# A change to a kernel

A Trainium2 kernel in raw Bass. Each change is traced through the code before it is run; then its result is given, and at the end why.

## The kernel

This version passes the check below. Parts that the changes do not touch are left out, as marked.

~~~python
import concourse.bass as bass
from concourse import mybir
from contextlib import ExitStack
def rwkv_time_mix_then_routed_moe(
    nc: bass.Bass,
    x_d: bass.AP,
    wkT_d: bass.AP,
    wvT_d: bass.AP,
    wrT_d: bass.AP,
    woT_d: bass.AP,
    cols_d: bass.AP,
    router_d: bass.AP,
# ... lines 13 to 17 left out
):
# ... lines 19 to 21 left out
    AXX = mybir.AxisListType.X
    P = 128
    T, C = x_d.shape
    E = router_d.shape[1]
    F = b1_d.shape[1]
    K = 2
    NT = T // P
    CT = 4
    CW = CT * P
    NC = T // CW
    NF = F // P
    WE = 3 * F
    NS = K * T // P + E - 1
    NSP = NS + NS % 2
    KN = K * NT
    EPS = 1e-5
    NEG = -1e38
    NB3 = E * C // P
# ... lines 40 to 42 left out
    bias_d = nc.dram_tensor("bias_rows", (3, 2, E * F), f32, kind="Internal").ap()
    with ExitStack() as ctx:
        def sb(name, shape, dt=f32):
            return ctx.enter_context(nc.sbuf_tensor(name, shape, dt))
        def sem(name):
            return ctx.enter_context(nc.semaphore(name))
        ident = sb("ident", [P, P])
        ones = sb("ones", [P, P])
        before = sb("before", [P, P])
        iota_f = sb("iota_f", [P, P])
        pair_id = sb("pair_id", [P, KN])
        sel_tmp = sb("sel_tmp", [P, P])
        sel = [sb(f"sel{i}", [P, P], f32r) for i in range(3)]
        cols = sb("cols", [C, 5])
        omix = sb("omix", [C, 3])
        wdec = sb("wdec", [C, 1])
        wdec_row = sb("wdec_row", [C, CW])
        wT = sb("wT", [C, 4, C])
        wcur = sb("wcur", [C, 3, C])
        wprev = sb("wprev", [C, 3, C])
        router = sb("router", [C, E])
        w_raw = sb("w_raw", [P, 2, WE])
        w_two = sb("w_two", [P, E * 2 * WE], f32r)
        b_raw = sb("b_raw", [P, 3, E * F // P])
        b_hi = sb("b_hi", [P, 3, E * F // P], f32r)
        b_lo = sb("b_lo", [P, 3, E * F // P], f32r)
        xs = sb("xs", [P, NT, C])
        stats = sb("stats", [P, 2 * NT, 6])
        mv = sb("mv", [P, 2 * NT, 2])
        vare = sb("vare", [P, 2 * NT])
        lnv = sb("lnv", [P, 2 * NT])
# ... lines 74 to 80 stand in the diff
        sca_i = sb("sca_i", [P, NSP], i32)
        gat_now = sb("gat_now", [P, 2], i32)
        sca_now = sb("sca_now", [P, 2], i32)
        psum = [ctx.enter_context(nc.psum_tensor(f"bank{i}", [P, 512], f32)) for i in range(8)]
        consts_ready = sem("consts_ready")
        pool_step = sem("pool_step")
        cols_in, proj_in, router_in, bias_in = sem("cols_in"), sem("proj_in"), sem("router_in"), sem("bias_in")
        x_in = [sem(f"x_in{c}") for c in range(NC)]
        wdec_exp, mix_ready, wscaled = sem("wdec_exp"), sem("mix_ready"), sem("wscaled")
        w_in = [sem("w_in0"), sem("w_in1")]
        whi_ready, wlo_ready = sem("whi_ready"), sem("wlo_ready")
        bhi_ready, blo_ready, bias_out, bias_back, bias_zero, bias_pad = (
            sem("bhi_ready"), sem("blo_ready"), sem("bias_out"), sem("bias_back"), sem("bias_zero"), sem("bias_pad"))
# ... lines 94 to 106 stand in the diff
            sem("n_ready"), sem("q1_ready"), sem("q_ready"))
# ... lines 108 to 115 stand in the diff
        gat_ready, sca_ready, pool_passed = sem("gat_ready"), sem("sca_ready"), sem("pool_passed")
        idx_ready, offs_ready = sem("idx_ready"), sem("offs_ready")
        rows_in = [sem("rows_in0"), sem("rows_in1")]
        rowsT_psum, xh_ready, xl_ready = sem("rowsT_psum"), sem("xh_ready"), sem("xl_ready")
        h1_psum, h2_psum, silu_ready, hid_ready = sem("h1_psum"), sem("h2_psum"), sem("silu_ready"), sem("hid_ready")
        hidT_psum, hh_ready, hl_ready = sem("hidT_psum"), sem("hh_ready"), sem("hl_ready")
        y_psum, y_ready = sem("y_psum"), sem("y_ready")
        y_out = [sem("y_out0"), sem("y_out1")]
        z_in = [sem(f"z_in{c}") for c in range(NC)]
        mixed, out_ready, out_stored = sem("mixed"), sem("out_ready"), sem("out_stored")
        def sp(name, shape, dt=f32):
            return phase.enter_context(nc.sbuf_tensor(name, shape, dt))
        with ExitStack() as phase:
            xn = sp("xn", [P, 2, CT, C])
# ... lines 130 to 142 stand in the diff
        late = ctx.enter_context(ExitStack())
        phase = late
        bias = sp("bias", [P, E * F], f32r)
        with ExitStack() as phase:
# ... lines 147 to 149 left out
            pr = sp("pr", [P, NT, E])
            cand = sp("cand", [P, NT, E])
            desc = sp("desc", [P, E])
            oh = [sp(f"oh{k}", [P, NT, E]) for k in range(K)]
            mask = sp("mask", [P, E, NT])
            tot = sp("tot", [P, E, NT])
            keep = sp("keep", [P, E, NT])
            incl = sp("incl", [P, E, NT])
            pos = sp("pos", [P, E, NT])
            tcount = sp("tcount", [P, E, NT])
# ... lines 160 to 162 left out
            red = sp("red", [P, NT])
# ... lines 164 to 174 left out
        with ExitStack() as phase:
# ... lines 176 to 179 left out
            hid = sp("hid", [P, 2, F])
            hh = sp("hh", [P, 2, F], f32r)
            hl = sp("hl", [P, 2, F], f32r)
# ... lines 183 to 193 stand in the diff
                    raw[:, 2 * F:].rearrange("p (b c) -> p b c", c=C))
        def split_blocks(e):
            at = e * 2 * WE
            up = w_two[:, at:at + 4 * F].rearrange("p (b h f) -> p h b f", h=2, f=F)
            down = w_two[:, at + 4 * F:at + 2 * WE].rearrange("p (b h c) -> p h b c", h=2, c=C)
            return (up[:, 0], up[:, 1]), (down[:, 0], down[:, 1])
        @block.sync
        def _(sp):
            sp.dma_start(cols[:], cols_d).then_inc(cols_in, 16)
            for c in range(NC):
                sp.dma_start(tiles(xs, c), x_d.rearrange("(n p) c -> p n c", p=P)[:, c * CT:(c + 1) * CT])\
                  .then_inc(x_in[c], 16)
                if c == 0:
                    for i, w in enumerate((wkT_d, wvT_d, wrT_d, woT_d)):
                        sp.dma_start(wT[:, i], w).then_inc(proj_in, 16)
            sp.dma_start(router[:], router_d).then_inc(router_in, 16)
            sp.dma_start(b_raw[:, 0], b1_d.rearrange("e (q f) -> (e q) f", q=P // E)).then_inc(bias_in, 16)
            sp.dma_start(b_raw[:, 1], b2_d.rearrange("e (q f) -> (e q) f", q=P // E)).then_inc(bias_in, 16)
            sp.dma_start(b_raw[:, 2, 0:NB3], b3_d.rearrange("e (q h) -> (e q) h", q=P // E))\
              .then_inc(bias_in, 16)
            for e in range(E):
                if e >= 2:
                    sp.wait_ge(wlo_ready, e - 1)
                sp.dma_start(w_raw[:, e % 2], wexp_d[:, e]).then_inc(w_in[e % 2], 16)
                if e == 1:
                    sp.wait_ge(bhi_ready, 1)
                    sp.wait_ge(blo_ready, 1)
                    for h, b in enumerate((b_hi, b_lo)):
                        part = b[:].bitcast(f32)
                        sp.dma_start(bias_d[0:2, h].rearrange("b (p f) -> p b f", p=P), part[:, 0:2]).then_inc(bias_out, 16)
                        sp.dma_start(bias_d[2, h, 0:E * C].rearrange("(p f) -> p f", p=P), part[:, 2, 0:NB3])\
                          .then_inc(bias_out, 16)
# ... lines 226 to 232 stand in the diff
            sp.wait_ge(bias_zero, 1)
            sp.dma_start(bias[0:6, :].bitcast(f32), bias_d.rearrange("b h f -> (b h) f"))\
              .then_inc(bias_back, 16)
            sp.wait_ge(y_out[0], 16 * ((NS + 1) // 2))
            sp.wait_ge(y_out[1], 16 * (NS // 2))
            for c in range(NC):
                for k in range(K):
                    sp.dma_start(zrow[:, k, c * CT:(c + 1) * CT],
                                 z_d[k * T + c * CW:k * T + (c + 1) * CW].rearrange("(n p) c -> p n c", p=P))\
                      .then_inc(z_in[c], 16)
            for c in range(NC):
                sp.wait_ge(out_ready, c + 1)
                sp.dma_start(out_d.rearrange("(n p) c -> p n c", p=P)[:, c * CT:(c + 1) * CT], tiles(xs, c))\
                  .then_inc(out_stored, 16)
            sp.wait_ge(out_stored, 16 * NC)
        @block.gpsimd
        def _(pool):
            g = nc.gpsimd
            g.memset(ident[:], 0.0).then_inc(pool_step, 1)
            g.memset(ones[:], 1.0).then_inc(pool_step, 1)
            pool.wait_ge(pool_step, 2)
            g.affine_select(out=ident[:], in_=ident[:], compare_op=ALU.not_equal, fill=1.0, base=0,
                            pattern=[[-1, P]], channel_multiplier=1).then_inc(pool_step, 1)
            g.affine_select(out=before[:], in_=ones[:], compare_op=ALU.is_gt, fill=0.0, base=0,
# ... lines 257 to 262 left out
            g.memset(xnT[:, 0:1], 0.0).then_inc(xnT_pad, 1)
            g.memset(mst[:, 0:1], NEG).then_inc(state_pad, 1)
            g.memset(num[:, 0:1], 0.0).then_inc(state_pad, 1)
            g.memset(den[:, 0:1], 0.0).then_inc(state_pad, 1)
            n = 6
            for i in range(3):
                g.affine_select(out=sel_tmp[:], in_=ones[:], compare_op=ALU.is_ge, fill=0.0, base=-2 * i,
# ... lines 270 to 273 left out
                                pattern=[[0, P]], channel_multiplier=-1).then_inc(pool_step, 1)
                n += 1
                pool.wait_ge(pool_step, n)
# ... lines 277 to 307 stand in the diff
                    pool.sem_inc(pool_passed, 1)
                g.tensor_copy(gat_now[:, p:p + 1], gat_i[:, bass.ds(j, 1)]).then_inc(gat_ready, 1)
                pool.wait_ge(gat_ready, j + 1)
# ... lines 311 to 326 left out
            for c in range(NC):
                pool.wait_ge(xn2_out[c], 16)
# ... lines 329 to 339 left out
        def _(act):
            a = nc.scalar
            act.preload_act_table_set("natural_log_exp_and_others")
            act.wait_ge(cols_in, 16)
            a.activation(wdec[:], cols[:, 0:1], ACT.Exp).then_inc(wdec_exp, 1)
# ... lines 345 to 409 stand in the diff
                if not first:
                    act.wait_ge(h2_psum, j - 1)
                a.activation(xh[:, p], pe_rows[:, 0:P], ACT.Copy).then_inc(xh_ready, 1)
# ... lines 413 to 417 left out
            def hid_hi(j, p, first=False):
# ... lines 419 to 421 left out
                a.activation(hh[:, p], pe_hT[p][:], ACT.Copy).then_inc(hh_ready, 1)
# ... lines 423 to 440 left out
            hid_hi(NS - 2, (NS - 2) % 2)
            hid_hi(NS - 1, (NS - 1) % 2)
# ... lines 443 to 458 stand in the diff
                v.tensor_tensor(nwt[:, s], nwt[:, s], vare[:, s], ALU.mult).then_inc(newton, 1)
                dve.wait_ge(newton, 3 * n - 1)
# ... lines 461 to 466 stand in the diff
            v.tensor_scalar(wdec[:], wdec[:], -1.0, None, ALU.mult).then_inc(mix_ready, 1)
            v.memset(wdec_row[:], 0.0).then_inc(mix_ready, 1)
            dve.wait_ge(mix_ready, 3)
            v.tensor_scalar(wdec_row[:], wdec_row[:], wdec[:, 0:1], None, ALU.add).then_inc(mix_ready, 1)
            dve.wait_ge(proj_in, 64)
            for i in range(3):
# ... lines 473 to 557 stand in the diff
                ins.then_inc(route, 1)
# ... lines 559 to 567 stand in the diff
            step(v.memset(keep[:, :, 0:1], 0.0))
            dve.wait_ge(exp_ready, 1)
            step(v.tensor_reduce(red[:], pr[:], AXX, ALU.add))
            step(v.reciprocal(red[:], red[:]))
            step(v.tensor_tensor(pr[:], pr[:], over_e(red[:]), ALU.mult))
            for k in range(K):
                step(v.tensor_reduce(gates[:, k], pr[:], AXX, ALU.max))
                step(v.tensor_tensor(cand[:], pr[:], over_e(gates[:, k]), ALU.is_equal))
                step(v.tensor_tensor(cand[:], cand[:], desc[:].unsqueeze(1).broadcast_to([P, NT, E]), ALU.mult))
                step(v.tensor_reduce(red[:], cand[:], AXX, ALU.max))
                step(v.tensor_tensor(oh[k][:], cand[:], over_e(red[:]), ALU.is_equal))
                if k == 0:
                    step(v.scalar_tensor_tensor(pr[:], oh[0][:], -2.0, pr[:], ALU.mult, ALU.add))
            v.tensor_tensor(mask[:], oh[0][:].rearrange("p n e -> p e n"), oh[1][:].rearrange("p n e -> p e n"),
# ... lines 582 to 588 stand in the diff
            step(v.tensor_tensor(pos[:].rearrange(flat), ps_T2[:, 0:E * NT], pos[:].rearrange(flat), ALU.add))
            step(v.tensor_scalar(tcount[:], iota_f[:, 0:NT].unsqueeze(1).broadcast_to([P, E, NT]), float(P), None,
                                 ALU.mult))
            step(v.tensor_tensor(tcount[:], incl[:, :, NT - 1:NT].broadcast_to([P, E, NT]), tcount[:], ALU.is_gt))
            step(v.tensor_reduce(ntile[:], tcount[:], AXX, ALU.add))
            step(v.tensor_tensor_scan(tend[:], ones[:, 0:E], ntile[:], 0.0, ALU.mult, ALU.add))
            step(v.tensor_tensor(tbase[:], tend[:], ntile[:], ALU.subtract))
            step(v.scalar_tensor_tensor(pos[:], tbase[:].unsqueeze(2).broadcast_to([P, E, NT]), float(P), pos[:],
                                        ALU.mult, ALU.add))
            for k in range(K):
                step(v.tensor_tensor(cand[:], oh[k][:], pos[:].rearrange("p e n -> p n e"), ALU.mult))
                step(v.tensor_reduce(slot[:, k * NT:(k + 1) * NT], cand[:], AXX, ALU.add))
            step(v.tensor_copy(slot_i[:], slot[:]))
            step(v.tensor_scalar(lo_i[:], slot_i[:], P - 1, None, ALU.bitwise_and))
            step(v.tensor_scalar(hi_i[:], slot_i[:], P.bit_length() - 1, None, ALU.logical_shift_right))
            step(v.tensor_copy(lo_f[:], lo_i[:]))
            step(v.tensor_copy(hi_f[:], hi_i[:]))
            step(v.tensor_tensor(hi_oh[:], iota_f[:, 0:NSP].unsqueeze(1).broadcast_to([P, KN, NSP]),
                                 hi_f[:].unsqueeze(2).broadcast_to([P, KN, NSP]), ALU.is_equal))
            v.tensor_tensor(hi_id[:], hi_oh[:], pair_id[:].unsqueeze(2).broadcast_to([P, KN, NSP]), ALU.mult)\
# ... lines 609 to 629 left out
            def hidden(j, p, first=False):
# ... lines 631 to 634 left out
                v.tensor_tensor(hid[:, p], silu[:, p], pe_h2[p][:], ALU.mult).then_inc(hid_ready, 1)
            def hid_lo(j, p):
                dve.wait_ge(hh_ready, j + 1)
                v.tensor_tensor(hl[:, p], pe_hT[p][:], hh[:, p].bitcast(f32), ALU.subtract).then_inc(hl_ready, 1)
# ... lines 639 to 672 left out
            for c in range(NC):
                dve.wait_ge(z_in[c], 16 * K)
                for k in range(K):
                    for t in range(c * CT, (c + 1) * CT):
                        last = v.scalar_tensor_tensor(xs[:, t], zrow[:, k, t], gates[:, k, t:t + 1], xs[:, t],
                                                      ALU.mult, ALU.add)
                        last.then_inc(mixed, 1)
                    if k == 0:
                        dve.wait_ge(mixed, 2 * CT * c + CT)
                dve.wait_ge(mixed, 2 * CT * (c + 1))
                v.sem_inc(out_ready, 1)
        @block.tensor
# ... lines 685 to 712 stand in the diff
                    for t in range(CT):
# ... lines 714 to 736 stand in the diff
            for kn in range(KN):
                if kn % (KN // 4) == 0:
                    pe.wait_ge(onehot_lo, kn // (KN // 4) + 1)
                last = m.matmul(ps_L[:, 256:256 + NSP], onehot[:, kn], hi_id[:, kn], start=kn == 0, stop=kn == KN - 1)
            last.then_inc(idx_psum, 1)
            def expert_of(j):
                _, (e,) = nc.values_load_multi_w_load_instructions(
# ... lines 744 to 746 left out
            def rows_T(j, p, landed, first=False):
# ... lines 748 to 750 left out
                m.transpose(pe_rows[:, 0:P], rows[:, p], ident[:]).then_inc(rowsT_psum, 1)
            def up(j, p, first=False):
                e = expert_of(j)
                pe.wait_ge(xl_ready, j + 1)
                for h, (bank, done, free) in enumerate(((pe_h1, h1_psum, silu_ready), (pe_h2, h2_psum, hid_ready))):
                    if not first:
                        pe.wait_ge(free, j - 1)
                    hi, lo = (w_two[:, bass.ds(e * (2 * WE) + (2 * h + i) * F, F)] for i in range(2))
# ... lines 759 to 761 left out
                    m.matmul(bank[p][:], xl[:, p], hi, start=False, stop=True)\
                     .then_inc(done, 1)
            def hid_T(j, p, first=False):
# ... lines 765 to 767 left out
                for f in range(NF):
                    last = m.transpose(pe_hT[p][:, f * P:(f + 1) * P], hid[:, p, f * P:(f + 1) * P], ident[:])
                last.then_inc(hidT_psum, 1)
            def down(j, p, first=False):
# ... lines 772 to 775 left out
                for f in range(NF):
                    part = slice(f * P, (f + 1) * P)
# ... lines 778 to 780 left out
                last = m.matmul(pe_y[:, 0:C], sel[2][:], bias[:, bass.ds(e * C, C)], start=False, stop=True)
                last.then_inc(y_psum, 1)
            pe.wait_ge(offs_ready, 1)
            pe.wait_ge(whi_ready, E)
            pe.wait_ge(wlo_ready, E)
# ... lines 786 to 812 left out
def kernel(**inputs):
# ... lines 814 to 817 left out
    B, T, C = a["L0_attn_x"].shape
    E, H, F = a["L0_ffn_w1"].shape
    P = 128
# ... lines 821 to 845 left out
~~~

## The check

Each version is built for the chip and then run in the instruction-level simulator with its race detector on. The run must end, and the outputs must be finite and agree with the reference within bounds. A version can fail by a data race, a semaphore race, a deadlock, NaN or inf, wrong values, a read of memory that it has not written, or a refusal by the build. The simulator fills memory that was never written with NaN and refuses most reads of bytes that still belong to an earlier tile. The race detector takes semaphore waits and drains, with what follows from them, as order. Queue order serves between TensorE's matmuls and transposes, except in the row-tile case below; on another engine it does not order a compute instruction's write after an earlier compute instruction's read, whatever the distance. It also counts as data races, when nothing orders them, two engines on one PSUM bank and 32-partition quadrant, reads included; two matmuls from different row tiles of one tiling mode into one bank and quadrant; and two Pool instructions in which different Q7 cores both read or both write the same 16 partitions, the cores being counted from each operand's start partition. A wait on an engine's compute instruction covers its earlier compute instructions. Most reads of SBUF or PSUM bytes last written under another tensor's name are refused, padding included.

## Change 1, to the kernel above

~~~diff
--- before.py
+++ after.py
@@ -74,7 +74,7 @@
         rstd0 = sb("rstd0", [P, 2 * NT])
         nwt = sb("nwt", [P, 2 * NT])
         rstd = sb("rstd", [P, 2 * NT])
-        lg = sb("lg", [P, NT, E])
+        nmr = sb("nmr", [P, 2 * NT])
         gates = sb("gates", [P, K, NT])
         te_i = sb("te_i", [1, NSP], i32)
         gat_i = sb("gat_i", [P, NSP], i32)
@@ -94,13 +94,12 @@
         stats_ready, aggr_ready, vare_ready, lnv_ready, rstd0_ready, newton, rstd_ready = (
             sem("stats_ready"), sem("aggr_ready"), sem("vare_ready"), sem("lnv_ready"),
             sem("rstd0_ready"), sem("newton"), sem("rstd_ready"))
+        nmr_ready, qsum_ready = sem("nmr_ready"), sem("qsum_ready")
         xn_ready, xnT_psum, xnT_ready, xnT_pad = sem("xn_ready"), sem("xnT_psum"), sem("xnT_ready"), sem("xnT_pad")
         k_psum, v_psum, r_psum = sem("k_psum"), sem("v_psum"), sem("r_psum")
-        k_ready, v_ready, absr, expr, lnsig = sem("k_ready"), sem("v_ready"), sem("absr"), sem("expr"), sem("lnsig")
-        logsig_ready = sem("logsig_ready")
-        state_pad, m_ready, a_ready, b_ready, d_ready, dmin_ready, dmax_ready = (
-            sem("state_pad"), sem("m_ready"), sem("a_ready"), sem("b_ready"), sem("d_ready"),
-            sem("dmin_ready"), sem("dmax_ready"))
+        k_ready, v_ready, absr, er_ready = sem("k_ready"), sem("v_ready"), sem("absr"), sem("er_ready")
+        state_pad, m_ready, a_ready, b_ready, d_ready = (
+            sem("state_pad"), sem("m_ready"), sem("a_ready"), sem("b_ready"), sem("d_ready"))
         ea_ready, eb_ready, e1_ready, e2_ready = sem("ea_ready"), sem("eb_ready"), sem("e1_ready"), sem("e2_ready")
         pv_ready, num_ready, den_ready, n1_ready, n2_ready, n_ready, q1_ready, q_ready = (
             sem("pv_ready"), sem("num_ready"), sem("den_ready"), sem("n1_ready"), sem("n2_ready"),
@@ -108,8 +107,7 @@
         lnq_ready, scale_log, scale_ready, rwkv_ready = (
             sem("lnq_ready"), sem("scale_log"), sem("scale_ready"), sem("rwkv_ready"))
         o_psum, x2_ready, xn2_ready, xn2_out = sem("o_psum"), sem("x2_ready"), sem("xn2_ready"), [sem(f"xn2_out{c}") for c in range(NC)]
-        xn2T_psum, xn2T_ready, logits_psum, logits_ready = (
-            sem("xn2T_psum"), sem("xn2T_ready"), sem("logits_psum"), sem("logits_ready"))
+        xn2T_psum, xn2T_ready, logits_psum = sem("xn2T_psum"), sem("xn2T_ready"), sem("logits_psum")
         route, exp_ready, mask_ready, rank_psum, slot_ready, onehot_lo, onehot_hi, idx_psum = (
             sem("route"), sem("exp_ready"), sem("mask_ready"), sem("rank_psum"), sem("slot_ready"),
             sem("onehot_lo"), sem("onehot_hi"), sem("idx_psum"))
@@ -130,13 +128,12 @@
             xnT = sp("xnT", [C, 1 + T])
             kk = sp("kk", [C, 2, CW])
             vv = sp("vv", [C, 2, CW])
-            logsig = sp("logsig", [C, 2, CW])
-            rtmp = sp("rtmp", [C, CW])
+            er = sp("er", [C, 2, CW])
             mst = sp("mst", [C, 1 + T])
             num = sp("num", [C, 1 + T])
             den = sp("den", [C, 1 + T])
             ea, eb, e1, e2 = (sp(n, [C, CW]) for n in ("ea", "eb", "e1", "e2"))
-            pv, n1, q1, dd = (sp(n, [C, CW]) for n in ("pv", "n1", "q1", "dd"))
+            pv, n1, n2, q1, dd = (sp(n, [C, CW]) for n in ("pv", "n1", "n2", "q1", "dd"))
             rwkv = sp("rwkv", [C, CW])
             xn2 = sp("xn2", [P, 2, CT, C])
             xn2T = sp("xn2T", [C, CW])
@@ -183,11 +180,18 @@
             yrow = sp("yrow", [P, 2, C])
             zrow = sp("zrow", [P, K, NT, C])
         block = ctx.enter_context(nc.Block())
-        ps_T, ps_K, ps_V, ps_R, ps_O, ps_T2, ps_L, ps_X = psum
+        ps_T, ps_K, ps_V, ps_O, ps_T2, ps_L = psum[0:6]
+        ps_R = psum[6:8]
         pe_rows, pe_y = psum[0], psum[7]
         pe_h1, pe_h2, pe_hT = psum[1:3], psum[3:5], psum[5:7]
         def tiles(buf, c):
             return buf[:, c * CT:(c + 1) * CT]
+        def ln_tiles(g):
+            if g < 2:
+                return slice(CT, NT) if g else slice(0, CT)
+            return slice(NT + (g - 2) * CT, NT + (g - 1) * CT)
+        def ln_count(g):
+            return ln_tiles(g).stop
         def raw_blocks(e):
             raw = w_raw[:, e % 2]
             return (raw[:, 0:2 * F].rearrange("p (b f) -> p b f", f=F),
@@ -226,7 +230,7 @@
                         sp.dma_start(bias_d[2, h, E * C:].rearrange("(p f) -> p f", p=P), part[:, 2, NB3:])\
                           .then_inc(bias_out, 16)
             for c in range(NC):
-                sp.wait_ge(xn2_ready, CT * (c + 1))
+                sp.wait_ge(xn2_ready, c + 1)
                 sp.dma_start(xn2_d.rearrange("(n p) c -> p n c", p=P)[:, c * CT:(c + 1) * CT], xn2[:, c % 2])\
                   .then_inc(xn2_out[c], 16)
             sp.wait_ge(bias_out, 96)
@@ -277,31 +281,29 @@
             g.engine_nop().then_inc(consts_ready, 1)
             pool.wait_ge(bhi_ready, 1)
             g.tensor_tensor(b_lo[:], b_raw[:], b_hi[:].bitcast(f32), ALU.subtract).then_inc(blo_ready, 1)
-            for i in range(NC + 2):
-                c = i
-                if c < NC:
-                    pool.wait_ge(rstd_ready, 1 + 2 * max(c - 2, 0) + min(c, 2))
-                    if c >= 2:
-                        pool.wait_ge(xnT_psum, c - 1)
-                    for t in range(c * CT, (c + 1) * CT):
-                        g.tensor_scalar(xn[:, c % 2, t % CT], xs[:, t], mv[:, t, 0:1], rstd[:, t:t + 1],
-                                        ALU.subtract, ALU.mult).then_inc(xn_ready, 1)
-                c = i - 1
-                if 0 <= c < NC:
-                    t0 = c * CW
-                    pool.wait_ge(m_ready, c + 1)
-                    pool.wait_ge(k_ready, c + 1)
-                    if c:
-                        pool.wait_ge(den_ready, c)
-                    g.tensor_tensor(eb[:], kk[:, c % 2], mst[:, 1 + t0:1 + t0 + CW], ALU.subtract)\
-                     .then_inc(b_ready, 1)
-                    for e in range(2 * c, 2 * c + 2):
-                        pool.wait_ge(whi_ready, e + 1)
-                        for whole, (hi, lo) in zip(raw_blocks(e), split_blocks(e)):
-                            last = g.tensor_tensor(lo, whole, hi.bitcast(f32), ALU.subtract)
-                        last.then_inc(wlo_ready, 1)
+            def weights_lo(e):
+                pool.wait_ge(whi_ready, e + 1)
+                for whole, (hi, lo) in zip(raw_blocks(e), split_blocks(e)):
+                    last = g.tensor_tensor(lo, whole, hi.bitcast(f32), ALU.subtract)
+                last.then_inc(wlo_ready, 1)
+            def key_exponent(c):
+                pool.wait_ge(m_ready, c + 1)
+                g.tensor_tensor(eb[:], kk[:, c % 2], mst[:, 1 + c * CW:1 + (c + 1) * CW], ALU.subtract)\
+                 .then_inc(b_ready, 1)
+                pool.wait_ge(eb_ready, c + 1)
+                pool.wait_ge(v_ready, c + 1)
+                g.tensor_tensor(pv[:], eb[:], vv[:, c % 2], ALU.mult).then_inc(pv_ready, 1)
+            key_exponent(0)
+            for c in range(NC):
+                pool.wait_ge(n1_ready, c + 1)
+                g.tensor_tensor(n1[:], n1[:], n2[:], ALU.add).then_inc(n_ready, 1)
+                if c + 1 < NC:
+                    key_exponent(c + 1)
+                weights_lo(c)
             pool.wait_ge(rwkv_ready, NC)
             g.memset(bias[:].bitcast(f32), 0.0).then_inc(bias_zero, 1)
+            for e in range(NC, E):
+                weights_lo(e)
             def gather(j, p, waits=True):
                 if waits:
                     pool.wait_ge(rowsT_psum, j - 1)
@@ -345,65 +347,93 @@
             act.wait_ge(bias_in, 48)
             act.wait_ge(bias_pad, 1)
             a.activation(b_hi[:], b_raw[:], ACT.Copy).then_inc(bhi_ready, 1)
-            def inverse_root_guess(c, n):
+            def inverse_root_guess(g):
+                s, n = ln_tiles(g), g + 1
                 act.wait_ge(vare_ready, n)
-                a.activation(lnv[:, c * CT:(c + 1) * CT], vare[:, c * CT:(c + 1) * CT], ACT.Ln)\
-                 .then_inc(lnv_ready, 1)
+                a.activation(lnv[:, s], vare[:, s], ACT.Ln).then_inc(lnv_ready, 1)
                 act.wait_ge(lnv_ready, n)
-                a.activation(rstd0[:, c * CT:(c + 1) * CT], lnv[:, c * CT:(c + 1) * CT], ACT.Exp, scale=-0.5)\
-                 .then_inc(rstd0_ready, 1)
-            n_ln = 0
-            for i in range(NC + 2):
-                c = i
+                a.activation(rstd0[:, s], lnv[:, s], ACT.Exp, scale=-0.5).then_inc(rstd0_ready, 1)
+            def token_rows(c):
+                act.wait_ge(nmr_ready, 1 + (c > 0))
+                if c >= 2:
+                    act.wait_ge(xnT_psum, c - 1)
+                for t in range(c * CT, (c + 1) * CT):
+                    last = a.activation(xn[:, c % 2, t % CT], xs[:, t], ACT.Identity, bias=nmr[:, t:t + 1],
+                                        scale=rstd[:, t:t + 1])
+                last.then_inc(xn_ready, 1)
+                act.wait_ge(xnT_psum, c + 1)
+                a.activation(xnT[:, 1 + c * CW:1 + (c + 1) * CW], ps_T[:], ACT.Copy).then_inc(xnT_ready, 1)
+            def projections(c):
+                act.wait_ge(k_psum, c + 1)
+                if c >= 2:
+                    act.wait_ge(rwkv_ready, c - 1)
+                a.activation(kk[:, c % 2], ps_K[:], ACT.Copy).then_inc(k_ready, 1)
+                act.wait_ge(v_psum, c + 1)
+                a.activation(vv[:, c % 2], ps_V[:], ACT.Copy).then_inc(v_ready, 1)
+                act.wait_ge(r_psum, c + 1)
+                a.activation(er[:, c % 2], ps_R[c % 2][:], ACT.Abs).then_inc(absr, 1)
+                act.wait_ge(absr, c + 1)
+                a.activation(er[:, c % 2], er[:, c % 2], ACT.Exp, scale=-1.0).then_inc(er_ready, 1)
+            def weights_hi(e):
+                act.wait_ge(w_in[e % 2], 16 * (e // 2 + 1))
+                for whole, (hi, _) in zip(raw_blocks(e), split_blocks(e)):
+                    last = a.activation(hi, whole, ACT.Copy)
+                last.then_inc(whi_ready, 1)
+            def exponentials(c):
+                act.wait_ge(d_ready, c + 1)
+                a.activation(e2[:], dd[:], ACT.Exp).then_inc(e2_ready, 1)
+                a.activation(e1[:], dd[:], ACT.Exp, scale=-1.0).then_inc(e1_ready, 1)
+                act.wait_ge(b_ready, c + 1)
+                a.activation(eb[:], eb[:], ACT.Exp).then_inc(eb_ready, 1)
+            def decay_exponential(c):
+                act.wait_ge(a_ready, c + 1)
+                a.activation(ea[:], ea[:], ACT.Exp).then_inc(ea_ready, 1)
+            inverse_root_guess(0)
+            token_rows(0)
+            projections(0)
+            exponentials(0)
+            decay_exponential(0)
+            inverse_root_guess(1)
+            for c in range(1, NC):
+                token_rows(c)
+                if c == 1:
+                    projections(1)
+            for c in range(NC + 1):
+                if c >= 1:
+                    inverse_root_guess(1 + c)
                 if c < NC:
-                    n_ln += 1
-                    inverse_root_guess(c, n_ln)
-                    act.wait_ge(xnT_psum, c + 1)
-                    a.activation(xnT[:, 1 + c * CW:1 + (c + 1) * CW], ps_T[:], ACT.Copy).then_inc(xnT_ready, 1)
-                    act.wait_ge(k_psum, c + 1)
-                    if c >= 2:
-                        act.wait_ge(rwkv_ready, c - 1)
-                    a.activation(kk[:, c % 2], ps_K[:], ACT.Copy).then_inc(k_ready, 1)
-                    act.wait_ge(v_psum, c + 1)
-                    a.activation(vv[:, c % 2], ps_V[:], ACT.Copy).then_inc(v_ready, 1)
-                    act.wait_ge(r_psum, c + 1)
-                    if c:
-                        act.wait_ge(logsig_ready, c)
-                    a.activation(rtmp[:], ps_R[:], ACT.Abs).then_inc(absr, 1)
-                    act.wait_ge(absr, c + 1)
-                    a.activation(rtmp[:], rtmp[:], ACT.Exp, scale=-1.0).then_inc(expr, 1)
-                    act.wait_ge(expr, c + 1)
-                    act.wait_ge(consts_ready, 1)
-                    a.activation(rtmp[:], rtmp[:], ACT.Ln, bias=ones[:, 0:1]).then_inc(lnsig, 1)
-                c = i - 1
-                if 0 <= c < NC:
-                    act.wait_ge(a_ready, c + 1)
-                    a.activation(ea[:], ea[:], ACT.Exp).then_inc(ea_ready, 1)
-                    act.wait_ge(b_ready, c + 1)
-                    a.activation(eb[:], eb[:], ACT.Exp).then_inc(eb_ready, 1)
-                    act.wait_ge(dmin_ready, c + 1)
-                    a.activation(e2[:], e2[:], ACT.Exp).then_inc(e2_ready, 1)
-                    act.wait_ge(dmax_ready, c + 1)
-                    a.activation(e1[:], e1[:], ACT.Exp, scale=-1.0).then_inc(e1_ready, 1)
-                    for e in range(2 * c, 2 * c + 2):
-                        act.wait_ge(w_in[e % 2], 16 * (e // 2 + 1))
-                        for whole, (hi, _) in zip(raw_blocks(e), split_blocks(e)):
-                            last = a.activation(hi, whole, ACT.Copy)
-                        last.then_inc(whi_ready, 1)
                     act.wait_ge(q_ready, c + 1)
                     a.activation(q1[:], q1[:], ACT.Ln).then_inc(lnq_ready, 1)
+                if c >= 1:
+                    act.wait_ge(nmr_ready, 2 + c)
+                    if c >= 3:
+                        act.wait_ge(xn2_out[c - 3], 16)
+                        act.wait_ge(xn2T_psum, c - 2)
+                    for t in range((c - 1) * CT, c * CT):
+                        last = a.activation(xn2[:, (c - 1) % 2, t % CT], xs[:, t], ACT.Identity,
+                                            bias=nmr[:, NT + t:NT + t + 1], scale=rstd[:, NT + t:NT + t + 1])
+                    last.then_inc(xn2_ready, 1)
+                if c + 1 < NC:
+                    exponentials(c + 1)
+                if c < NC:
                     act.wait_ge(scale_log, c + 1)
-                    a.activation(q1[:], q1[:], ACT.Exp, scale=-1.0).then_inc(scale_ready, 1)
-                c = i - 2
-                if 0 <= c:
-                    n_ln += 1
-                    inverse_root_guess(NC + c, n_ln)
-                    act.wait_ge(xn2T_psum, c + 1)
-                    if c:
-                        act.wait_ge(logits_psum, c)
+                    a.activation(q1[:], q1[:], ACT.Exp).then_inc(scale_ready, 1)
+                if c + 1 < NC:
+                    decay_exponential(c + 1)
+                if c >= 1:
+                    act.wait_ge(xn2T_psum, c)
+                    if c >= 2:
+                        act.wait_ge(logits_psum, c - 1)
                     a.activation(xn2T[:], ps_T2[:], ACT.Copy).then_inc(xn2T_ready, 1)
+                if c + 2 < NC:
+                    projections(c + 2)
+                if c < NC:
+                    weights_hi(c)
+            for e in range(NC, E - 1):
+                weights_hi(e)
             act.wait_ge(route, 2)
             a.activation(pr[:], pr[:], ACT.Exp).then_inc(exp_ready, 1)
+            weights_hi(E - 1)
             act.preload_act_table_set("silu_and_others")
             def x_hi(j, p, first=False):
                 act.wait_ge(rowsT_psum, j + 1)
@@ -443,16 +473,17 @@
         @block.vector
         def _(dve):
             v = nc.vector
-            counts = {}
-            def root(c, n):
-                s = slice(c * CT, (c + 1) * CT)
-                for t in range(c * CT, (c + 1) * CT):
+            def statistics(g):
+                s, n = ln_tiles(g), ln_count(g)
+                for t in range(s.start, s.stop):
                     v.bn_stats(stats[:, t], xs[:, t % NT]).then_inc(stats_ready, 1)
-                dve.wait_ge(stats_ready, CT * n)
-                for t in range(c * CT, (c + 1) * CT):
+                dve.wait_ge(stats_ready, n)
+                for t in range(s.start, s.stop):
                     v.bn_aggr(mv[:, t], stats[:, t]).then_inc(aggr_ready, 1)
-                dve.wait_ge(aggr_ready, CT * n)
+                dve.wait_ge(aggr_ready, n)
                 v.tensor_scalar(vare[:, s], mv[:, s, 1], EPS, None, ALU.add).then_inc(vare_ready, 1)
+            def newton_step(g):
+                s, n = ln_tiles(g), g + 1
                 dve.wait_ge(rstd0_ready, n)
                 v.tensor_tensor(nwt[:, s], rstd0[:, s], rstd0[:, s], ALU.mult).then_inc(newton, 1)
                 dve.wait_ge(newton, 3 * n - 2)
@@ -461,6 +492,9 @@
                 v.tensor_scalar(nwt[:, s], nwt[:, s], -0.5, 1.5, ALU.mult, ALU.add).then_inc(newton, 1)
                 dve.wait_ge(newton, 3 * n)
                 v.tensor_tensor(rstd[:, s], rstd0[:, s], nwt[:, s], ALU.mult).then_inc(rstd_ready, 1)
+                dve.wait_ge(rstd_ready, n)
+                v.scalar_tensor_tensor(nmr[:, s], mv[:, s, 0], -1.0, rstd[:, s], ALU.mult, ALU.mult)\
+                 .then_inc(nmr_ready, 1)
             dve.wait_ge(cols_in, 16)
             v.tensor_scalar(omix[:], cols[:, 2:5], -1.0, 1.0, ALU.mult, ALU.add).then_inc(mix_ready, 1)
             dve.wait_ge(wdec_exp, 1)
@@ -473,85 +507,78 @@
                 v.tensor_scalar(wcur[:, i], wT[:, i], cols[:, 2 + i:3 + i], None, ALU.mult).then_inc(wscaled, 1)
                 v.tensor_scalar(wprev[:, i], wT[:, i], omix[:, i:i + 1], None, ALU.mult).then_inc(wscaled, 1)
             v.memset(b_raw[:, 2, NB3:], 0.0).then_inc(bias_pad, 1)
-            n_ln = 0
-            for i in range(NC + 2):
-                c = i
-                if c < NC:
-                    dve.wait_ge(x_in[c], 16)
-                    n_ln += 1
-                    root(c, n_ln)
-                    dve.wait_ge(lnsig, c + 1)
-                    if c >= 2:
-                        dve.wait_ge(scale_log, c - 1)
-                    v.scalar_tensor_tensor(logsig[:, c % 2], ps_R[:], 0.0, rtmp[:], ALU.min, ALU.subtract)\
-                     .then_inc(logsig_ready, 1)
-                c = i - 1
-                if 0 <= c < NC:
-                    t0 = c * CW
-                    now, prev = slice(1 + t0, 1 + t0 + CW), slice(t0, t0 + CW)
-                    k_c, v_c = kk[:, c % 2], vv[:, c % 2]
+            def state_exponents(c, part):
+                t0 = c * CW
+                now, prev = slice(1 + t0, 1 + t0 + CW), slice(t0, t0 + CW)
+                if part == 0:
                     if c == 0:
                         dve.wait_ge(state_pad, 3)
                         dve.wait_ge(mix_ready, 4)
                     dve.wait_ge(k_ready, c + 1)
-                    v.tensor_tensor_scan(mst[:, now], wdec_row[:], k_c, mst[:, t0:t0 + 1], ALU.add, ALU.max)\
+                    v.tensor_tensor_scan(mst[:, now], wdec_row[:], kk[:, c % 2], mst[:, t0:t0 + 1], ALU.add, ALU.max)\
                      .then_inc(m_ready, 1)
                     dve.wait_ge(m_ready, c + 1)
+                    v.scalar_tensor_tensor(dd[:], kk[:, c % 2], cols[:, 1:2], mst[:, prev], ALU.add, ALU.subtract)\
+                     .then_inc(d_ready, 1)
+                else:
                     v.scalar_tensor_tensor(ea[:], mst[:, prev], wdec[:, 0:1], mst[:, now], ALU.add, ALU.subtract)\
                      .then_inc(a_ready, 1)
-                    v.scalar_tensor_tensor(dd[:], k_c, cols[:, 1:2], mst[:, prev], ALU.add, ALU.subtract)\
-                     .then_inc(d_ready, 1)
-                    dve.wait_ge(d_ready, c + 1)
-                    v.tensor_scalar(e2[:], dd[:], 0.0, None, ALU.min).then_inc(dmin_ready, 1)
-                    v.tensor_scalar(e1[:], dd[:], 0.0, None, ALU.max).then_inc(dmax_ready, 1)
+            for c in range(NC):
+                dve.wait_ge(x_in[c], 16)
+                if c == 0:
+                    statistics(0)
+                    newton_step(0)
+            statistics(1)
+            state_exponents(0, 0)
+            state_exponents(0, 1)
+            newton_step(1)
+            for c in range(NC + 1):
+                if c < NC:
+                    t0 = c * CW
+                    now, prev = slice(1 + t0, 1 + t0 + CW), slice(t0, t0 + CW)
+                    dve.wait_ge(ea_ready, c + 1)
                     dve.wait_ge(eb_ready, c + 1)
-                    dve.wait_ge(v_ready, c + 1)
-                    v.tensor_tensor(pv[:], eb[:], v_c, ALU.mult).then_inc(pv_ready, 1)
-                    dve.wait_ge(ea_ready, c + 1)
                     v.tensor_tensor_scan(den[:, now], ea[:], eb[:], den[:, t0:t0 + 1], ALU.mult, ALU.add)\
                      .then_inc(den_ready, 1)
+                if c >= 1:
+                    dve.wait_ge(o_psum, c)
+                    v.tensor_tensor(tiles(xs, c - 1), ps_O[:].rearrange("p (t c) -> p t c", c=C), tiles(xs, c - 1),
+                                    ALU.add).then_inc(x2_ready, 1)
+                if c < NC:
                     dve.wait_ge(pv_ready, c + 1)
                     v.tensor_tensor_scan(num[:, now], ea[:], pv[:], num[:, t0:t0 + 1], ALU.mult, ALU.add)\
                      .then_inc(num_ready, 1)
+                if c >= 1:
+                    dve.wait_ge(x2_ready, c)
+                    statistics(1 + c)
+                if c < NC:
                     dve.wait_ge(e1_ready, c + 1)
                     dve.wait_ge(den_ready, c + 1)
-                    v.tensor_tensor(q1[:], e1[:], den[:, prev], ALU.mult).then_inc(q1_ready, 1)
-                    dve.wait_ge(e2_ready, c + 1)
-                    v.tensor_tensor(dd[:], e2[:], v_c, ALU.mult).then_inc(n2_ready, 1)
+                    v.scalar_tensor_tensor(q1[:], e1[:], 1.0, den[:, prev], ALU.min, ALU.mult).then_inc(q1_ready, 1)
+                    v.scalar_tensor_tensor(n2[:], e2[:], 1.0, vv[:, c % 2], ALU.min, ALU.mult).then_inc(n2_ready, 1)
                     dve.wait_ge(q1_ready, c + 1)
-                    v.tensor_tensor(q1[:], q1[:], e2[:], ALU.add).then_inc(q_ready, 1)
+                    v.scalar_tensor_tensor(q1[:], e2[:], 1.0, q1[:], ALU.min, ALU.add).then_inc(qsum_ready, 1)
                     dve.wait_ge(num_ready, c + 1)
-                    v.tensor_tensor(n1[:], e1[:], num[:, prev], ALU.mult).then_inc(n1_ready, 1)
-                    dve.wait_ge(n2_ready, c + 1)
-                    dve.wait_ge(n1_ready, c + 1)
-                    v.tensor_tensor(n1[:], n1[:], dd[:], ALU.add).then_inc(n_ready, 1)
+                    v.scalar_tensor_tensor(n1[:], e1[:], 1.0, num[:, prev], ALU.min, ALU.mult).then_inc(n1_ready, 1)
+                    dve.wait_ge(er_ready, c + 1)
+                    dve.wait_ge(qsum_ready, c + 1)
+                    v.scalar_tensor_tensor(q1[:], er[:, c % 2], 1.0, q1[:], ALU.add, ALU.mult).then_inc(q_ready, 1)
+                if c >= 1:
+                    newton_step(1 + c)
+                if c + 1 < NC:
+                    state_exponents(c + 1, 0)
+                if c < NC:
                     dve.wait_ge(lnq_ready, c + 1)
-                    dve.wait_ge(logsig_ready, c + 1)
-                    v.tensor_tensor(q1[:], q1[:], logsig[:, c % 2], ALU.subtract).then_inc(scale_log, 1)
+                    v.scalar_tensor_tensor(q1[:], ps_R[c % 2][:], 0.0, q1[:], ALU.min, ALU.subtract)\
+                     .then_inc(scale_log, 1)
+                if c + 1 < NC:
+                    state_exponents(c + 1, 1)
+                if c < NC:
                     dve.wait_ge(scale_ready, c + 1)
                     dve.wait_ge(n_ready, c + 1)
                     if c:
                         dve.wait_ge(o_psum, c)
                     v.tensor_tensor(rwkv[:], n1[:], q1[:], ALU.mult).then_inc(rwkv_ready, 1)
-                c = i - 2
-                if 0 <= c:
-                    dve.wait_ge(o_psum, c + 1)
-                    v.tensor_tensor(tiles(xs, c), ps_O[:].rearrange("p (t c) -> p t c", c=C), tiles(xs, c), ALU.add)\
-                     .then_inc(x2_ready, 1)
-                    dve.wait_ge(x2_ready, c + 1)
-                    n_ln += 1
-                    root(NC + c, n_ln)
-                    dve.wait_ge(rstd_ready, n_ln)
-                    if c >= 2:
-                        dve.wait_ge(xn2_out[c - 2], 16)
-                        dve.wait_ge(xn2T_psum, c - 1)
-                    for t in range(c * CT, (c + 1) * CT):
-                        v.tensor_scalar(xn2[:, c % 2, t % CT], xs[:, t], mv[:, NT + t, 0:1],
-                                        rstd[:, NT + t:NT + t + 1], ALU.subtract, ALU.mult).then_inc(xn2_ready, 1)
-                    dve.wait_ge(logits_psum, c + 1)
-                    v.tensor_copy(lg[:, c * CT:(c + 1) * CT],
-                                  ps_L[:, c * CT * E:(c + 1) * CT * E].rearrange("p (t e) -> p t e", e=E))\
-                     .then_inc(logits_ready, 1)
             n = [0]
             def step(ins):
                 n[0] += 1
@@ -559,9 +586,10 @@
                 dve.wait_ge(route, n[0])
             def over_e(t):
                 return t.unsqueeze(2).broadcast_to([P, NT, E])
-            dve.wait_ge(logits_ready, NC)
-            step(v.tensor_reduce(red[:], lg[:], AXX, ALU.max))
-            step(v.tensor_tensor(pr[:], lg[:], over_e(red[:]), ALU.subtract))
+            logits = ps_L[:, 0:NT * E].rearrange("p (n e) -> p n e", e=E)
+            dve.wait_ge(logits_psum, NC)
+            step(v.tensor_reduce(red[:], logits, AXX, ALU.max))
+            step(v.tensor_tensor(pr[:], logits, over_e(red[:]), ALU.subtract))
             v.memset(keep[:], 1.0).then_inc(route, 1)
             n[0] += 1
             step(v.tensor_scalar(desc[:], iota_f[:, 0:E], -1.0, float(E), ALU.mult, ALU.add))
@@ -582,7 +610,7 @@
                             ALU.add).then_inc(mask_ready, 1)
             dve.wait_ge(rank_psum, 1)
             flat = "p e n -> p (e n)"
-            step(v.tensor_copy(tot[:].rearrange(flat), ps_X[:, 0:E * NT]))
+            step(v.tensor_copy(tot[:].rearrange(flat), ps_K[:, 0:E * NT]))
             step(v.tensor_tensor_scan(incl[:].rearrange(flat), keep[:].rearrange(flat), tot[:].rearrange(flat),
                                       0.0, ALU.mult, ALU.add))
             step(v.tensor_tensor(pos[:], incl[:], tot[:], ALU.subtract))
@@ -685,28 +713,49 @@
         def _(pe):
             m = nc.tensor
             pe.wait_ge(consts_ready, 1)
-            for i in range(NC + 2):
-                c = i
+            def rows_to_channels(c):
+                pe.wait_ge(xn_ready, c + 1)
+                if c:
+                    pe.wait_ge(xnT_ready, c)
+                for t in range(CT):
+                    last = m.transpose(ps_T[:, t * P:(t + 1) * P], xn[:, c % 2, t], ident[:])
+                last.then_inc(xnT_psum, 1)
+            def project(c):
+                pe.wait_ge(xnT_ready, c + 1)
+                if c == 0:
+                    pe.wait_ge(wscaled, 6)
+                    pe.wait_ge(xnT_pad, 1)
+                for w, (bank, done, free, n) in enumerate(((ps_K, k_psum, k_ready, c), (ps_V, v_psum, v_ready, c),
+                                                           (ps_R[c % 2], r_psum, scale_log, c - 1))):
+                    if n >= 1:
+                        pe.wait_ge(free, n)
+                    m.matmul(bank[:], wcur[:, w], xnT[:, 1 + c * CW:1 + (c + 1) * CW], start=True, stop=False)
+                    m.matmul(bank[:], wprev[:, w], xnT[:, c * CW:(c + 1) * CW], start=False, stop=True)\
+                     .then_inc(done, 1)
+            rows_to_channels(0)
+            project(0)
+            for c in range(1, NC):
+                rows_to_channels(c)
+                if c == 1:
+                    project(1)
+            for c in range(NC + 1):
+                if c >= 1:
+                    pe.wait_ge(xn2_ready, c)
+                    if c >= 2:
+                        pe.wait_ge(xn2T_ready, c - 1)
+                    for t in range(CT):
+                        last = m.transpose(ps_T2[:, t * P:(t + 1) * P], xn2[:, (c - 1) % 2, t], ident[:])
+                    last.then_inc(xn2T_psum, 1)
+                    pe.wait_ge(xn2T_ready, c)
+                    if c == 1:
+                        pe.wait_ge(router_in, 16)
+                    for t in range(CT):
+                        n = ((c - 1) * CT + t) * E
+                        last = m.matmul(ps_L[:, n:n + E], xn2T[:, t * P:(t + 1) * P], router[:], start=True, stop=True)
+                    last.then_inc(logits_psum, 1)
+                if c + 2 < NC:
+                    project(c + 2)
                 if c < NC:
-                    pe.wait_ge(xn_ready, CT * (c + 1))
-                    if c:
-                        pe.wait_ge(xnT_ready, c)
-                    for t in range(CT):
-                        last = m.transpose(ps_T[:, t * P:(t + 1) * P], xn[:, c % 2, t], ident[:])
-                    last.then_inc(xnT_psum, 1)
-                    pe.wait_ge(xnT_ready, c + 1)
-                    if c == 0:
-                        pe.wait_ge(wscaled, 6)
-                        pe.wait_ge(xnT_pad, 1)
-                    for w, (bank, done, free) in enumerate(((ps_K, k_psum, k_ready), (ps_V, v_psum, v_ready),
-                                                            (ps_R, r_psum, logsig_ready))):
-                        if c:
-                            pe.wait_ge(free, c)
-                        m.matmul(bank[:], wcur[:, w], xnT[:, 1 + c * CW:1 + (c + 1) * CW], start=True, stop=False)
-                        m.matmul(bank[:], wprev[:, w], xnT[:, c * CW:(c + 1) * CW], start=False, stop=True)\
-                         .then_inc(done, 1)
-                c = i - 2
-                if 0 <= c:
                     pe.wait_ge(rwkv_ready, c + 1)
                     if c:
                         pe.wait_ge(x2_ready, c)
@@ -714,23 +763,8 @@
                         last = m.matmul(ps_O[:, t * C:(t + 1) * C], rwkv[:, t * P:(t + 1) * P], wT[:, 3],
                                         start=True, stop=True)
                     last.then_inc(o_psum, 1)
-                    pe.wait_ge(xn2_ready, CT * (c + 1))
-                    if c:
-                        pe.wait_ge(xn2T_ready, c)
-                    for t in range(CT):
-                        last = m.transpose(ps_T2[:, t * P:(t + 1) * P], xn2[:, c % 2, t], ident[:])
-                    last.then_inc(xn2T_psum, 1)
-                    pe.wait_ge(xn2T_ready, c + 1)
-                    if c == 0:
-                        pe.wait_ge(router_in, 16)
-                    else:
-                        pe.wait_ge(logits_ready, c)
-                    for t in range(CT):
-                        n = (c * CT + t) * E
-                        last = m.matmul(ps_L[:, n:n + E], xn2T[:, t * P:(t + 1) * P], router[:], start=True, stop=True)
-                    last.then_inc(logits_psum, 1)
             pe.wait_ge(mask_ready, 1)
-            m.matmul(ps_X[:, 0:E * NT], ones[:], mask[:].rearrange("p e n -> p (e n)"), start=True, stop=True)
+            m.matmul(ps_K[:, 0:E * NT], ones[:], mask[:].rearrange("p e n -> p (e n)"), start=True, stop=True)
             m.matmul(ps_T2[:, 0:E * NT], before[:], mask[:].rearrange("p e n -> p (e n)"), start=True, stop=True)\
              .then_inc(rank_psum, 1)
             pe.wait_ge(onehot_hi, 1)
~~~

### Trace

1. The hunks, in order.
- SBUF names: `lg` goes, `nmr` [P, 2*NT] comes. `logsig` and `rtmp` go, `er` and `n2` come.
- Semaphores: `nmr_ready`, `qsum_ready` and `er_ready` come. `expr`, `lnsig`, `logsig_ready`, `dmin_ready`, `dmax_ready` and `logits_ready` go.
- PSUM: `ps_R` becomes banks 6 and 7, `ps_O`, `ps_T2` and `ps_L` become 3, 4 and 5, and `ps_X` is replaced by `ps_K`.
- Layer norm groups: `ln_tiles(g)` and `ln_count(g)`.
- Sync: the `xn2_ready` threshold becomes `c + 1`.
- Pool: loses the normalisation, gains `pv` and the `n1 + n2` add. Weight low parts go one per chunk, the rest after `rwkv_ready`.
- Scalar: gains `xn` and `xn2`, exponentials of unclamped `dd`, and a new order of `weights_hi`.
- Vector: clamps after the exponentials, new order, `ps_R` read late, logits read from PSUM.
- PE: rows and projections run ahead, and the output projection comes at the end of each trip.

2. Sizes. The old code does experts `range(2 * c, 2 * c + 2)` for c < NC. It waits for a load of each, and PE waits for `whi_ready` E, so E = 2·NC. With `P // E` dividing evenly and NT·E below the index columns at 256 of `ps_L`, 8·NC² ≤ 256 leaves NC = 1, 2 or 4. NC = 4, E = 8, NT = 16 fits the `c >= 3` branches; the shape itself is not printed.

3. Layer norm counts. Group 0 is tiles 0..3 (wait 4), group 1 is 4..15 (wait 16), group 2 is 16..19 (wait 20), group 5 is 28..31 (wait 32). `newton` reaches 3n per group, and `nmr_ready` reaches g+1. `token_rows(c)` waits 1 or 2; the `xn2` trip c waits 2+c, which is group 1+c. These agree.

4. Is the algebra preserved? q becomes (er+1)·(e1·den+e2), and the scale is exp(min(r,0) − ln q), equal to sigmoid(r)/(e1·den+e2). `-mean*rstd` as bias with `rstd` as scale gives the same normalisation. The `ps_R` operand is the only PSUM input of its instruction, which is legal.

5. Does the unclamped exponential stay finite? `mst[:, 0:1]` is −1e38, so the first `dd` column is about 1e38 and `a.activation(e2[:], dd[:], ACT.Exp)` gives +inf there. Every reader applies `1.0 ... ALU.min`, giving 1, and e1 is 0 in that column. The inf never reaches an output or makes a NaN. The stated check asks for finite outputs, so this stays a secondary risk.

6. Reuse of `eb` and `pv`. Pool writes `eb` for c+1 after `pool.wait_ge(n1_ready, c + 1)`. Vector issued that n1 after both scans and after waiting `pv_ready`. Pool's own read of `eb`, vector's den read and vector's `pv` read are all covered.

7. Reuse of `n1`, `q1` and `ea` on vector. The rwkv product of c−1 reads n1 and q1. The next writes follow `dve.wait_ge(o_psum, c)`, and PE issued that output after `rwkv_ready`, so completion is implied. `ea` is rewritten after `num_ready` has been waited for. `n2` is rewritten after `n_ready`.

8. Reuse of `dd`, `e1` and `e2`. Scalar writes e1 and e2 after `d_ready` c+1, which follows vector's readers of c−1. Vector rewrites `dd` after `e1_ready`, and e2 was issued before e1. Closed.

9. `ps_R`. `project(2)` waits `scale_log` 1 before bank 6. Vector's read there followed `er_ready` 1, so the scalar Abs is done too. PE at trip 0 waits on that before the output product, and nothing feeding `scale_log` 1 needs the product.

10. Startup. Scalar needs `nmr_ready` 1, then k, v and r of chunk 0, `d_ready` 1, `b_ready` 1 and `a_ready` 1. Vector gives `state_exponents(0, 0)` and `(0, 1)` before `newton_step(1)`, and pool starts with `key_exponent(0)`. This proceeds.

11. Does moving weight splitting later affect the sync queue? Sync runs first
`if e >= 2: sp.wait_ge(wlo_ready, e - 1)` for e = 0..7, and only after that loop
`sp.wait_ge(xn2_ready, c + 1)` with the store that increments `xn2_out[c]`. Thus no `xn2_out` increment is issued until e = 7 passes `wlo_ready` 6.

12. Who gives `wlo_ready` 6? Pool does `weights_lo(c)` once per trip, values 1..4 for c = 0..3. Then comes `pool.wait_ge(rwkv_ready, NC)`, and only after it `for e in range(NC, E)`. So `wlo_ready` 5 and 6 need `rwkv_ready` 4. The old code made two per chunk, reaching 6 after chunk 2.

13. Follow scalar at NC = 4.
- Trip 0: q1 log, `exponentials(1)`, scale, `decay_exponential(1)`, `projections(2)`, `weights_hi(0)`.
- Trips 1 and 2 end with `weights_hi(1)` and `weights_hi(2)`, so `whi_ready` is 3, and pool brings `wlo_ready` to 3.
- Sync then passes e = 4 (needs 3) and stands at e = 5, which needs 4.
- Trip 3: scalar does the q1 log, then meets `if c >= 3: act.wait_ge(xn2_out[c - 3], 16)`, that is `xn2_out[0]`.
- Its `scale_ready` 4 and `weights_hi(3)` stand behind that wait on the same queue.

14. Is there any other supply? Pool's `weights_lo(3)` waits `whi_ready` 4, which is `weights_hi(3)`, behind scalar's wait. Sync waits `wlo_ready` 4 before any store of `xn2`. Scalar waits `xn2_out[0]`, sync waits pool, pool waits scalar: a closed cycle. Even with `weights_hi(3)` available, sync would next need `wlo_ready` 5, behind `rwkv_ready` 4, which needs scalar's `scale_ready` 4. The cycle depends on no timing.

15. Why the old order ran: scalar did not wait on `xn2_out`. Vector waited for `xn2_out[0]` only at i = 4, when experts 0..5 had been split in i = 1..3, so sync could leave its weight loop.

16. Remaining places. The logits move to bank 5 and are read after `logits_psum` NC; PE's next writes to that bank follow the routing work. `ps_K` for the totals is last read by scalar long before `mask_ready`. Nothing here comes earlier.

17. Weighing. For NC = 4 the sync, pool and scalar cycle is certain on every schedule. The transient inf at token 0 would be met sooner only if intermediate values were refused, and the stated rule is about outputs. No race was found in the reused buffers. The forecast is that the simulator stops with scalar at `xn2_out[0]` and sync at `wlo_ready` 4.

Verdict before the run: it deadlocks (chance of passing: 5 in 100).

### Result

The version produced NaN or inf.

~~~text
NonfiniteError: dt.float32@dd_set:[[512, 128], [1, 512]]_acted has 128 nonfinite elements, 0.1953125%
~~~

## Why change 1 failed

Another version passed the same check. Against the failing version:

~~~diff
--- before.py
+++ after.py
@@ -98,8 +98,9 @@
         xn_ready, xnT_psum, xnT_ready, xnT_pad = sem("xn_ready"), sem("xnT_psum"), sem("xnT_ready"), sem("xnT_pad")
         k_psum, v_psum, r_psum = sem("k_psum"), sem("v_psum"), sem("r_psum")
         k_ready, v_ready, absr, er_ready = sem("k_ready"), sem("v_ready"), sem("absr"), sem("er_ready")
-        state_pad, m_ready, a_ready, b_ready, d_ready = (
-            sem("state_pad"), sem("m_ready"), sem("a_ready"), sem("b_ready"), sem("d_ready"))
+        state_pad, m_ready, a_ready, b_ready, d_ready, dmin_ready, dmax_ready = (
+            sem("state_pad"), sem("m_ready"), sem("a_ready"), sem("b_ready"), sem("d_ready"),
+            sem("dmin_ready"), sem("dmax_ready"))
         ea_ready, eb_ready, e1_ready, e2_ready = sem("ea_ready"), sem("eb_ready"), sem("e1_ready"), sem("e2_ready")
         pv_ready, num_ready, den_ready, n1_ready, n2_ready, n_ready, q1_ready, q_ready = (
             sem("pv_ready"), sem("num_ready"), sem("den_ready"), sem("n1_ready"), sem("n2_ready"),
@@ -215,24 +216,28 @@
             sp.dma_start(b_raw[:, 1], b2_d.rearrange("e (q f) -> (e q) f", q=P // E)).then_inc(bias_in, 16)
             sp.dma_start(b_raw[:, 2, 0:NB3], b3_d.rearrange("e (q h) -> (e q) h", q=P // E))\
               .then_inc(bias_in, 16)
-            for e in range(E):
+            def load_weights(e):
                 if e >= 2:
                     sp.wait_ge(wlo_ready, e - 1)
                 sp.dma_start(w_raw[:, e % 2], wexp_d[:, e]).then_inc(w_in[e % 2], 16)
-                if e == 1:
-                    sp.wait_ge(bhi_ready, 1)
-                    sp.wait_ge(blo_ready, 1)
-                    for h, b in enumerate((b_hi, b_lo)):
-                        part = b[:].bitcast(f32)
-                        sp.dma_start(bias_d[0:2, h].rearrange("b (p f) -> p b f", p=P), part[:, 0:2]).then_inc(bias_out, 16)
-                        sp.dma_start(bias_d[2, h, 0:E * C].rearrange("(p f) -> p f", p=P), part[:, 2, 0:NB3])\
-                          .then_inc(bias_out, 16)
-                        sp.dma_start(bias_d[2, h, E * C:].rearrange("(p f) -> p f", p=P), part[:, 2, NB3:])\
-                          .then_inc(bias_out, 16)
+            load_weights(0)
+            load_weights(1)
+            sp.wait_ge(bhi_ready, 1)
+            sp.wait_ge(blo_ready, 1)
+            for h, b in enumerate((b_hi, b_lo)):
+                part = b[:].bitcast(f32)
+                sp.dma_start(bias_d[0:2, h].rearrange("b (p f) -> p b f", p=P), part[:, 0:2]).then_inc(bias_out, 16)
+                sp.dma_start(bias_d[2, h, 0:E * C].rearrange("(p f) -> p f", p=P), part[:, 2, 0:NB3])\
+                  .then_inc(bias_out, 16)
+                sp.dma_start(bias_d[2, h, E * C:].rearrange("(p f) -> p f", p=P), part[:, 2, NB3:])\
+                  .then_inc(bias_out, 16)
             for c in range(NC):
+                load_weights(2 + c)
                 sp.wait_ge(xn2_ready, c + 1)
                 sp.dma_start(xn2_d.rearrange("(n p) c -> p n c", p=P)[:, c * CT:(c + 1) * CT], xn2[:, c % 2])\
                   .then_inc(xn2_out[c], 16)
+            for e in range(2 + NC, E):
+                load_weights(e)
             sp.wait_ge(bias_out, 96)
             sp.wait_ge(bias_zero, 1)
             sp.dma_start(bias[0:6, :].bitcast(f32), bias_d.rearrange("b h f -> (b h) f"))\
@@ -380,9 +385,10 @@
                     last = a.activation(hi, whole, ACT.Copy)
                 last.then_inc(whi_ready, 1)
             def exponentials(c):
-                act.wait_ge(d_ready, c + 1)
-                a.activation(e2[:], dd[:], ACT.Exp).then_inc(e2_ready, 1)
-                a.activation(e1[:], dd[:], ACT.Exp, scale=-1.0).then_inc(e1_ready, 1)
+                act.wait_ge(dmin_ready, c + 1)
+                a.activation(e2[:], e2[:], ACT.Exp).then_inc(e2_ready, 1)
+                act.wait_ge(dmax_ready, c + 1)
+                a.activation(e1[:], e1[:], ACT.Exp, scale=-1.0).then_inc(e1_ready, 1)
                 act.wait_ge(b_ready, c + 1)
                 a.activation(eb[:], eb[:], ACT.Exp).then_inc(eb_ready, 1)
             def decay_exponential(c):
@@ -520,6 +526,9 @@
                     dve.wait_ge(m_ready, c + 1)
                     v.scalar_tensor_tensor(dd[:], kk[:, c % 2], cols[:, 1:2], mst[:, prev], ALU.add, ALU.subtract)\
                      .then_inc(d_ready, 1)
+                    dve.wait_ge(d_ready, c + 1)
+                    v.tensor_scalar(e2[:], dd[:], 0.0, None, ALU.min).then_inc(dmin_ready, 1)
+                    v.tensor_scalar(e1[:], dd[:], 0.0, None, ALU.max).then_inc(dmax_ready, 1)
                 else:
                     v.scalar_tensor_tensor(ea[:], mst[:, prev], wdec[:, 0:1], mst[:, now], ALU.add, ALU.subtract)\
                      .then_inc(a_ready, 1)
@@ -554,12 +563,13 @@
                 if c < NC:
                     dve.wait_ge(e1_ready, c + 1)
                     dve.wait_ge(den_ready, c + 1)
-                    v.scalar_tensor_tensor(q1[:], e1[:], 1.0, den[:, prev], ALU.min, ALU.mult).then_inc(q1_ready, 1)
-                    v.scalar_tensor_tensor(n2[:], e2[:], 1.0, vv[:, c % 2], ALU.min, ALU.mult).then_inc(n2_ready, 1)
+                    v.tensor_tensor(q1[:], e1[:], den[:, prev], ALU.mult).then_inc(q1_ready, 1)
+                    dve.wait_ge(e2_ready, c + 1)
+                    v.tensor_tensor(n2[:], e2[:], vv[:, c % 2], ALU.mult).then_inc(n2_ready, 1)
                     dve.wait_ge(q1_ready, c + 1)
-                    v.scalar_tensor_tensor(q1[:], e2[:], 1.0, q1[:], ALU.min, ALU.add).then_inc(qsum_ready, 1)
+                    v.tensor_tensor(q1[:], e2[:], q1[:], ALU.add).then_inc(qsum_ready, 1)
                     dve.wait_ge(num_ready, c + 1)
-                    v.scalar_tensor_tensor(n1[:], e1[:], 1.0, num[:, prev], ALU.min, ALU.mult).then_inc(n1_ready, 1)
+                    v.tensor_tensor(n1[:], e1[:], num[:, prev], ALU.mult).then_inc(n1_ready, 1)
                     dve.wait_ge(er_ready, c + 1)
                     dve.wait_ge(qsum_ready, c + 1)
                     v.scalar_tensor_tensor(q1[:], er[:, c % 2], 1.0, q1[:], ALU.add, ALU.mult).then_inc(q_ready, 1)
~~~

The message decides the case. It names the acted-on result of `dd` and 128 nonfinite elements of [128, 512], which is 0.1953125%, or one column.

Pool sets `g.memset(mst[:, 0:1], NEG)` with `NEG = -1e38`. For chunk 0, `prev` starts at that column, so `dd` is `kk` plus `cols[:, 1:2]` minus -1e38, about 1e38 at token 0 in each of 128 channels. `a.activation(e2[:], dd[:], ACT.Exp)` overflows to inf there. The next line takes Exp with `scale=-1.0` and gives 0, so only the first is at fault.

The earlier kernel computed `v.tensor_scalar(e2[:], dd[:], 0.0, None, ALU.min)` and the matching max before the exponentials, and that protected it. The repair restores both clamps with `dmin_ready` and `dmax_ready`, runs Exp on `e2` and `e1`, and drops the later `1.0 ... ALU.min`. This removes the overflow at its source.

On a chip the harm is unlikely (not run): every vector reader of `e2` and `e1` applied the min with 1.0 first, and min(exp(d), 1) equals exp(min(d, 0)), so token 0 gets 1 whether Exp gives inf or a large finite value. The checker objects to the intermediate value.

The trace in hindsight. Step 5 did the arithmetic correctly, "gives +inf there", and then dismissed it because the check "asks for finite outputs". It did not weigh that the check also lists "NaN or inf" among the failures without limiting it to the outputs. Step 17 repeated this and ranked the cycle first. Order also went against it: `exponentials(0)` is issued before scalar's main loop, hence before any `xn2_out` wait, so the inf is met first even if the cycle is real.

Steps 11 to 14 follow the printed queues correctly for NC = 4. Step 2, however, admits NC = 2, where `if c >= 3` never fires and that cycle does not close, so the deadlock verdict rested on an unprinted shape, although step 17 itself said "For NC = 4". No run shows the deadlock. The passing version does not have it: `load_weights(2 + c)` alternates with the `xn2` stores, so the store of chunk 0 needs only `wlo_ready` 1.

To carry over. When a clamp moves from before an exponential to after it, evaluate the unclamped argument at the sentinel start state (-1e38 here). Treat an intermediate inf as a failure of this check even where every later reader clamps it.
